# A change to a kernel

A Trainium2 kernel in raw Bass. Each change is traced through the code before it is run; then its result is given, and at the end why.

## The inputs

The reference program's inputs, by name, type and shape:

~~~text
L0_attn_x: float32 [4, 1024, 256]
L0_attn_q_w: float32 [256, 256]
L0_attn_k_w: float32 [256, 256]
L0_attn_v_w: float32 [256, 256]
L0_attn_q_b: float32 [256]
L0_attn_k_b: float32 [256]
L0_attn_v_b: float32 [256]
L0_attn_out_w: float32 [256, 256]
L0_attn_out_b: float32 [256]
L0_ffn_ln1_w: float32 [256]
L0_ffn_ln2_w: float32 [256]
L0_ffn_Wq: float32 [256, 256]
L0_ffn_Wk: float32 [256, 256]
L0_ffn_Wv: float32 [256, 256]
L0_ffn_Wo: float32 [256, 256]
L0_ffn_A: float32 [256, 16]
L0_ffn_B: float32 [16, 1024]
L0_ffn_W_in_base: float32 [1024, 256]
L0_ffn_W_up_base: float32 [1024, 256]
L0_ffn_W_down: float32 [256, 1024]
~~~

## The kernel

This version passes the check below. Parts that the changes do not touch are left out, as marked.

~~~python
from collections import namedtuple
from contextlib import ExitStack
import numpy as np
import concourse.bass as bass
from concourse import mybir
F32 = mybir.dt.float32
BF16 = mybir.dt.bfloat16
F32R = mybir.dt.float32r
ALU = mybir.AluOpType
ACT = mybir.ActivationFunctionType
AX = mybir.AxisListType
P = 128
B, S, D = 4, 1024, 256
H, HD = 16, 16
# ... lines 15 to 19 left out
CT = CH // P
HALVES = S // CH
GH = 4
GROUPS = B * H // GH
GD = GH * HD
NG = H // GH
ST = S // P
VW = 32
PARTS = 3
HALF = P // 2
# ... lines 30 to 35 left out
SLOTS = 2 * STACKS
# ... lines 37 to 50 left out
    def sb(self, name, shape, dt=F32, ctx=None):
        return (ctx or self.ctx).enter_context(self.nc.sbuf_tensor(name, shape, dt))
    def ps(self, name, shape, ctx, dt=F32):
        return ctx.enter_context(self.nc.psum_tensor(name, shape, dt))
    def sem(self, name):
        return self.ctx.enter_context(self.nc.semaphore(name))
def build(nc, a, out):
    with ExitStack() as ctx:
        p = Program(nc, ctx, a, out)
        p.q_scr = [nc.dram_tensor(f"q_scr{n}", (2, B * D, S), F32, kind="Internal").ap() for n in range(2)]
        p.k_scr = [nc.dram_tensor(f"k_scr{n}", (2, B * D, S), F32, kind="Internal").ap() for n in range(2)]
        p.v_scr = [nc.dram_tensor(f"v_scr{n}", (B * HALVES, P, CT * H * VW), F32, kind="Internal").ap() for n in range(2)]
        p.att_scr = [nc.dram_tensor(f"att_scr{n}", (GROUPS, S, GD), F32, kind="Internal").ap() for n in range(2)]
        p.u_scr = nc.dram_tensor("u_scr", (B * S, D), F32, kind="Internal").ap()
        p.zT_scr = nc.dram_tensor("zT_scr", (D, B * S), F32, kind="Internal").ap()
# ... lines 66 to 72 stand in the diff
        p.ks = [p.sb("k0", K_SHAPE, F32R)]
        p.va = [p.sb(f"v{s}", [P, ST, GH, VW]) for s in range(VSETS)]
# ... lines 75 to 81 stand in the diff
        p.ones_in = p.sem("ones_in")
        p.waits_apart = p.sem("waits_apart")
        with nc.Block() as block:
# ... lines 85 to 99 left out
def constants(p, block):
# ... lines 101 to 103 left out
    def load_x(sp, n):
        lo, hi = x_rows[n]
        sp.dma_start(p.x_all[:, lo // P:hi // P, :], p.a["x"][lo:hi, :].rearrange("(t p) c -> p t c", p=P)).then_inc(p.x_in[n], 16)
    p.load_x = load_x
    p.constants_set, p.ident_made, p.rows_clear = p.sem("constants_set"), p.sem("ident_made"), p.sem("rows_clear")
# ... lines 109 to 115 left out
    def _(pool):
        nc.gpsimd.memset(p.eps[:, 0:1], LN_EPS).then_inc(p.constants_set, 1)
        nc.gpsimd.memset(p.eps[:, 1:2], RMS_EPS).then_inc(p.constants_set, 1)
# ... lines 119 to 125 stand in the diff
                                    pattern=[[-1, P]], channel_multiplier=1).then_inc(made, 1)
        for form, step in ((0, -1), (1, 1)):
            nc.gpsimd.affine_select(out=p.causal[:, form, :], in_=p.causal[:, form, :], compare_op=ALU.is_ge, fill=MASKED, base=0,
                                    pattern=[[step, P]], channel_multiplier=-step).then_inc(shaped, 1)
        clear_rows(p, p.qs[0], p.ks[0], p.rows_clear)
    def place_constants(sp):
        sp.wait_ge(p.rows_clear, 2)
        set_ones(p, sp, p.ks[0], p.ones_in)
        sp.wait_ge(shaped, 3)
        for j in range(2):
            for half in range(2):
                to, of = slice(j * HALF, (j + 1) * HALF), slice(half * HALF, (half + 1) * HALF)
                sp.dma_start(p.pick[to, half, :], p.ident_bf[of, :]).then_inc(p.masks_in, 16)
                for form in range(2):
                    sp.dma_start(p.masks[form][to, half, :], p.causal[of, form, :]).then_inc(p.masks_in, 16)
    p.place_constants = place_constants
def clear_rows(p, q, k, done):
    p.nc.gpsimd.memset(q[:].bitcast(F32).rearrange("p c h t -> p (c h t)"), 0.0).then_inc(done, 1)
    p.nc.gpsimd.memset(k[:].bitcast(F32).rearrange("p h t -> p (h t)"), 0.0).then_inc(done, 1)
def set_ones(p, eng, k, done):
# ... lines 146 to 152 stand in the diff
def rows_in(w):
    return w.rearrange("(k p) n -> p k n", p=P)
def load_qk(p, sp, layer, g, q, k):
    for j in range(len(Q_HALVES)):
        load_part(p, sp, layer, g, q, k, j)
def load_part(p, sp, layer, g, q, k, j):
    s, of = g % SLOTS, min(g, GROUPS - 1)
    base, rows = s % 2 * HALF, slice(of * GD, (of + 1) * GD)
    to = slice(base + j * HD, base + (j + 1) * HD)
    for c in range(HALVES):
        sp.dma_start(q[to, c, :, :].bitcast(F32), p.q_scr[layer][Q_HALVES[j], rows, c * CH:(c + 1) * CH].rearrange("(h d) t -> d h t", d=HD)).then_inc(p.qk_in[layer][s], 16)
    sp.dma_start(k[to, :, :].bitcast(F32), p.k_scr[layer][K_HALVES[j], rows, :].rearrange("(h d) t -> d h t", d=HD)).then_inc(p.qk_in[layer][s], 16)
# ... lines 165 to 170 left out
def load_v(p, sp, layer, g):
    s, (b, hg) = g % VSETS, divmod(g, NG)
    for h in range(HALVES):
        sp.dma_start(p.va[s][:, h * CT:(h + 1) * CT, :, :].rearrange("p t h c -> p t (h c)"),
                     p.v_scr[layer][b * HALVES + h].rearrange("p (t n) -> p t n", t=CT)[:, :, hg * GH * VW:(hg + 1) * GH * VW]).then_inc(p.v_in[layer][s], 16)
def store_v(sp, scr, b, h, vout, stored):
    sp.dma_start(scr[bass.ds(b * HALVES + h, 1), :, :].rearrange("o p n -> p (o n)"), vout[:].rearrange("p t h c -> p (t h c)")).then_inc(stored, 16)
def project_rope(p, block):
    nc, a = p.nc, p.a
    with ExitStack() as ctx:
        def sb(name, shape, dt=F32):
            return p.sb("r_" + name, shape, dt, ctx)
        def sem(name):
            return p.sem("r_" + name)
        NAMES = ("v", "q", "qr", "k", "kr")
        w = sb("w", [P, len(NAMES), KC, D])
        w_half = [sb(f"w_{n}", [P, len(NAMES), KC, D], F32R) for n in ("hi", "lo")]
# ... lines 188 to 196 left out
        xnT = [[sb(f"xnT_{n}{h}", [P, KC, CH], F32R) for n in ("hi", "lo")] for h in range(2)]
# ... lines 198 to 260 left out
        def _(pool):
# ... lines 262 to 270 left out
            for j in range(len(NAMES)):
                pool.wait_ge(hi_made, j + 1)
                nc.gpsimd.tensor_tensor(w_half[1][:, j, :, :], w[:, j, :, :], w_half[0][:, j, :, :].bitcast(F32), ALU.subtract).then_inc(lo_made, 1)
# ... lines 274 to 276 left out
        def _(act):
# ... lines 278 to 291 left out
            def round_turned(b, h):
                act.wait_ge(t_done, chunk(b, h) + 1 + AHEAD)
                nc.scalar.copy(xnT[h][0][:], t_ps[:]).then_inc(hi_done, 1)
            def first_part(b, h, u):
# ... lines 296 to 298 left out
                nc.scalar.copy(parts[u][:, 0, :], t_sum[k][:]).then_inc(part_done[0], 1)
# ... lines 300 to 308 left out
            act.wait_ge(p.constants_set, 6)
# ... lines 310 to 313 left out
            for j in range(len(NAMES)):
                nc.scalar.copy(w_half[0][:, j, :, :], w[:, j, :, :]).then_inc(hi_made, 1)
# ... lines 316 to 319 left out
        def _(dve):
# ... lines 321 to 327 left out
            def invert(b, h):
                n = chunk(b, h)
                dve.wait_ge(sd_done, n + 1)
                nc.vector.reciprocal(rstd[h][:], sd[h][:]).then_inc(rstd_done, 1)
                dve.wait_ge(rstd_done, 2 * n + 1)
                nc.vector.scalar_tensor_tensor(shift[h][:], mv[h][:, :, 0], -1.0, rstd[h][:], ALU.mult, ALU.mult).then_inc(rstd_done, 1)
            def rest_turned(b, h):
                dve.wait_ge(hi_done, chunk(b, h) + 1)
                nc.vector.tensor_tensor(xnT[h][1][:], t_ps[:], xnT[h][0][:].bitcast(F32), ALU.subtract).then_inc(lo_done, 1)
            def turn_by_angle(b, h, u):
# ... lines 338 to 341 left out
                nc.vector.scalar_tensor_tensor(t_cos[k][:], pair_ps[k][:, 0, :], bias[:, j, m:m + 1], cos[:, cols],
                                               ALU.add, ALU.mult).then_inc(cos_done, 1)
                nc.vector.scalar_tensor_tensor(t_sin[k][:], pair_ps[k][:, 1, :], bias[:, j + 1, m:m + 1], sin[:, cols],
                                               ALU.add, ALU.mult).then_inc(sin_done, 1)
            def take_rest(b, h, u):
                k, n = u % 2, unit(b, h, u)
                dve.wait_ge(part_done[0], n + 1)
                nc.vector.tensor_tensor(parts[u][:, 1, :], t_sum[k][:], parts[u][:, 0, :].bitcast(F32), ALU.subtract).then_inc(part_done[1], 1)
# ... lines 350 to 389 left out
        def _(pe):
            def turn(b, h):
# ... lines 392 to 439 left out
def attention(p, block, layer, causal, before, behind):
    nc = p.nc
    va, att_scr, qk_in, v_in = p.va, p.att_scr[layer], p.qk_in[layer], p.v_in[layer]
    with ExitStack() as ctx:
        def sb(name, shape, dt=F32):
            return p.sb(f"a{layer}_" + name, shape, dt, ctx)
        def sem(name):
# ... lines 447 to 465 stand in the diff
        def pair_of(g):
            s = g % SLOTS
            return qs[s // 2], ks[s // 2], s % 2 * HALF
        last_copy = pair_of(GROUPS)
# ... lines 470 to 478 left out
        def pieces_of(g, kt, c):
            lo = first_q(kt, c)
            out = []
            if causal and c * CH + lo == kt * P:
                out.append((kt, 0, GH, lo, lo + P))
                lo += P
            if lo < CH:
                n = heads_a_bank(CH - lo)
                rest = [(kt, h, n, lo, CH) for h in range(0, GH, n)]
                out += [rest[h] for h in (0, 2, 1, 3)] if on_both(g, n) else rest
            return out
        def units_of(c):
            out = []
            for qt in range(c * CT, (c + 1) * CT):
                width = (qt + 1) * P if causal else S
                for lo in range(0, width, SLOT * CH):
                    hi = min(lo + SLOT * CH, width)
                    n = 1 if hi - lo > CH else min(GH, SLOT * heads_a_bank(hi - lo))
                    out += [(qt, h, n, lo, hi) for h in range(0, GH, n)]
            return out
        def ring_of(g, c):
            done_before = (g, 0) if c else (g - 1, 1)
            turned = (g + 1, 0) if c else (g, 1)
            units = units_of(c) if g + 1 < GROUPS else []
            tiles = key_tiles(c)
            columns = [GH * (CH - first_q(kt, c)) for kt in tiles]
            area = [n * (hi - lo) for qt, h, n, lo, hi in units]
            out, done, u = [], 0, 0
            for i, kt in enumerate(tiles):
                here = []
                done += columns[i]
                while u < len(units) and sum(area[:u + 1]) <= done:
                    here.append(("max", *units[u]))
                    u += 1
                if i == 0 and g >= 0 and turned[0] < GROUPS:
                    here.insert(1, ("turn", *turned))
                if i == 1 and done_before[0] >= 0:
                    here.append(("out", *done_before))
                if g == GROUPS - 1:
                    here += [("front", n) for n, at in enumerate(behind.FRONT) if at == (c, i)]
                out.append(here)
            assert u == len(units)
            return out
# ... lines 522 to 541 stand in the diff
        def bank_of(number):
            first = slot(number) * SLOT
            return ring[first // 2][:, first % 2:first % 2 + SLOT, :]
        piece_number, step_number, step_end = {}, {}, {}
        for g, c in halves:
            for kt in key_tiles(c):
                step_number[g, c, kt] = len(step_number)
# ... lines 549 to 574 stand in the diff
                if g == 0:
                    load_qk(p, sp, layer, 3, qs[1], ks[1])
                if g:
# ... lines 578 to 586 left out
                if g == NG + 1:
                    for c in range(HALVES):
                        sp.wait_ge(stored[c], 16 * NG)
                    behind.load_first(sp)
            store(GROUPS - 1, 1)
            for c in range(HALVES):
                sp.wait_ge(stored[c], 16 * GROUPS)
# ... lines 594 to 620 stand in the diff
                        number = front_number[behind.FRONT_ACT]
                        act.wait_ge(ring_full, number + 1)
                        behind.act_in_front(act, bank_of(number))
        @block.vector
        def _(dve):
            def maximum(g, number, qt, h, heads, lo, hi):
# ... lines 627 to 629 left out
                dve.wait_ge(ring_full, number + 1)
# ... lines 631 to 634 left out
                elif heads * width == CH:
                    scores = ps[:, 0, :].rearrange("p (n w) -> p n w", w=width)
                else:
                    scores = ps[:, :, 0:width]
# ... lines 639 to 687 stand in the diff
                for half in (form, 1 - form):
                    cols = slice(half * HALF, P) if form == 0 else slice(0, (half + 1) * HALF)
                    rows, first = slice(base, base + HALF), half == form
# ... lines 691 to 694 left out
            def score(g, number, qt, h, heads, first, end):
# ... lines 696 to 701 left out
                for i in range(heads):
                    for lo in range(first, end, CH):
                        hi = min(end, lo + CH)
                        added = diagonal and not filled and hi == end
                        bank, at = ((lo - first) // CH, 0) if width > CH else (i // in_bank, i % in_bank * width)
# ... lines 707 to 717 stand in the diff
                            mask(ps[:, bank, :].rearrange("p (n w) -> p n w", n=in_bank), base, 0, True)
                        last = nc.tensor.matmul(ps[:, bank, at:at + hi - lo], q[rows, qt // CT, h + i, qt % CT * P:(qt % CT + 1) * P], k[rows, h + i, lo:hi],
                                                start=not filled, stop=i % in_bank == in_bank - 1 if filled else not added)
                        if added:
                            last = mask(ps[:, bank, at + hi - lo - P:at + hi - lo].unsqueeze(1), base, 0, False)
                last.then_inc(ring_full, 1)
            def keys_by_queries(g, c, kt):
                for piece in pieces_of(g, kt, c):
                    _, h, heads, lo, hi = piece
                    n, width = piece_number[g, c, piece], hi - lo
                    diagonal = causal and c * CH + lo == kt * P
                    q, k, base = last_copy if on_both(g, heads) and h >= GH // 2 else pair_of(g)
                    rows = slice(base, base + AROWS)
# ... lines 731 to 737 stand in the diff
                            pe.wait_ge(exp_done, n - SB + 1)
                        if diagonal and i == 0:
                            mask(s_ps[n % SB][:].rearrange("p (n w) -> p n w", n=heads), base, 1, True)
                        ps = s_ps[n % SB][:, i * width:(i + 1) * width]
                        last = nc.tensor.matmul(ps, k[rows, h + i, kt * P:(kt + 1) * P], q[rows, c, h + i, lo:hi],
# ... lines 743 to 754 stand in the diff
            def weigh(g, c, kt, queries=None):
                j, (lo, hi) = step_number[g, c, kt], queries or (first_q(kt, c), CH)
                pe.wait_ge(exp_done, step_end[g, c, kt])
                if kt == 0:
                    if g or c:
                        pe.wait_ge(o_copied, HALVES * g + c)
# ... lines 761 to 767 left out
            def ring_work(g, where, entries):
                for entry in entries:
                    number = ring_number[where, entry]
                    kind, *rest = entry
                    if kind == "max":
                        yield from score(g, number, *rest)
                    elif kind == "turn":
# ... lines 775 to 783 stand in the diff
                        yield 0
                        turn_out(*rest, number)
            def begin(products):
                return [products, next(products, None)]
# ... lines 788 to 835 left out
            pe.wait_ge(p.ones_in, 16 * 2)
# ... lines 837 to 851 left out
        last_bank, last_o = ring[0][:, 0, :], o_ps[:]
        def scored(eng):
            eng.wait_ge(s_full, len(piece_number))
        def last_copy_o(act):
            act.wait_ge(pv_done, steps_until(GROUPS - 1, 1))
# ... lines 857 to 863 stand in the diff
        def last_divide(dve):
            o_t = last_bank.rearrange("p (n c) -> p n c", c=VW)
            dve.wait_ge(ring_full, last_out + 1)
            dve.wait_ge(stored[1], 16 * (GROUPS - 1))
            p.nc.vector.reciprocal(rden[1][:], o_t[:, :, HD]).then_inc(rden_done, 1)
            dve.wait_ge(rden_done, HALVES * GROUPS)
# ... lines 870 to 876 stand in the diff
        def buffers_free(eng):
            for c in range(HALVES):
                eng.wait_ge(stored[c], 16 * GROUPS)
        return Ended(ring_read, pieces_read, buffers_free, scored, last_copy_o, last_turn, last_divide)
def load_attention(sp, scr, b, h, att, loaded):
    for hg in range(NG):
        sp.dma_start(att[:, :, hg * GD:(hg + 1) * GD],
                     scr[bass.ds(b * NG + hg, 1), h * CH:(h + 1) * CH, :].rearrange("o (t p) c -> p (o t) c", p=P)).then_inc(loaded, 16)
def tile_of(x, n):
    return x[:, bass.ds(n, 1), :].rearrange("p o c -> p (o c)")
class ProjectionInputs:
    def __init__(self, p, lasting):
        def sb(name, shape):
            return p.sb("f_" + name, shape, F32, lasting)
# ... lines 891 to 903 left out
        self.loaded, self.scaled = p.sem("f_w_loaded"), p.sem("f_w_scaled")
    def prepare(self, pool):
        nc, a = self.p.nc, self.p.a
        for n, t in self.w.items():
# ... lines 908 to 913 stand in the diff
            for kc in range(KC):
                t = self.w[name][:, kc, :]
# ... lines 916 to 921 stand in the diff
    def load_first(self, sp):
        for h in range(HALVES):
# ... lines 924 to 926 left out
    def front_products(self, pe, n, ps):
# ... lines 928 to 935 left out
        else:
            rows = ps.rearrange("p k (t c) -> p (k t) c", c=D)
            for t in range(CT):
                for kc in range(KC):
                    yield D
# ... lines 941 to 947 stand in the diff
        else:
# ... lines 949 to 955 stand in the diff
            for t in range(CT):
                nc.vector.bn_aggr(self.mv[0][0][:, t, :], self.stats[0][0][:, t, :]).then_inc(self.mv_done[0], 1)
def project_ffn(p, block, inputs, before):
    nc = p.nc
    with ExitStack() as ctx:
        def sb(name, shape, dt=F32):
            return p.sb("f_" + name, shape, dt, ctx)
        def sem(name):
            return p.sem("f_" + name)
# ... lines 965 to 1056 left out
        def _(act):
# ... lines 1058 to 1071 left out
            def front_copy(b, h):
                act.wait_ge(att_turned, chunk(b, h) + 1 + AHEAD)
                nc.scalar.copy(attT[h][:], attT_ps[:]).then_inc(attT_done, 1)
            def split(b, h, i):
                k, n = i % 2, unit(b, h, i)
                act.wait_ge(parts_free[i], 16 * (chunk(b, h) + 1))
                act.wait_ge(unit_done, n + 1)
                nc.scalar.copy(parts[i][:, 0, :], unit_ps[k][:]).then_inc(part_done[0], 1)
            def step(b, h, norms, front):
                act.wait_ge(zT_free[h], 16 * (b + 1))
                act.wait_ge(z_turned, chunk(b, h) + 1 + AHEAD)
                nc.scalar.copy(zT[h][:], zT_ps[:]).then_inc(zT_done, 1)
# ... lines 1084 to 1108 left out
        def _(dve):
# ... lines 1110 to 1118 left out
            def invert(b, h, j):
                n = chunk(b, h)
                dve.wait_ge(sd_done[j], n + 1)
                nc.vector.reciprocal(rstd[j][h][:], sd[j][h][:]).then_inc(rstd_done[j], 1)
            def take_y(b, h):
# ... lines 1124 to 1126 left out
                nc.vector.tensor_tensor(y[h][:], row_ps[:], obias[:].unsqueeze(1).broadcast_to([P, CT, D]), ALU.add).then_inc(y_done, 1)
                dve.wait_ge(y_done, n + 2)
                moments(b, h, 0, lambda tile, t: y[h][:, t, :], None)
            def norm_y(b, h):
# ... lines 1131 to 1133 left out
                for t in range(CT):
                    nc.vector.tensor_scalar(yn[h][:, t, :], y[h][:, t, :], mv[0][h][:, t, 0:1], rstd[0][h][:, t:t + 1],
                                            ALU.subtract, ALU.mult).then_inc(yn_done, 1)
            def norm_x1(b, h):
# ... lines 1138 to 1140 left out
                nc.vector.tensor_tensor(scaled[h][:], mv[1][h][:, :, 1], rstd[1][h][:], ALU.mult).then_inc(scaled_done, 1)
                dve.wait_ge(scaled_done, n + 1)
                nc.vector.tensor_tensor(square[h][:], scaled[h][:], rstd[1][h][:], ALU.mult).then_inc(square_done, 1)
                dve.wait_ge(u_free[h], 16 * (b + 1))
                for t in range(CT):
                    nc.vector.tensor_scalar(u[h][:, t, :], tile_of(p.x_all, n * CT + t), mv[1][h][:, t, 0:1],
                                            rstd[1][h][:, t:t + 1], ALU.subtract, ALU.mult).then_inc(u_done, 1)
            def take_rest(b, h, i):
                k, n = i % 2, unit(b, h, i)
                dve.wait_ge(part_done[0], n + 1)
                nc.vector.tensor_tensor(parts[i][:, 1, :], unit_ps[k][:], parts[i][:, 0, :].bitcast(F32), ALU.subtract).then_inc(part_done[1], 1)
            def step(b, h, norms, front):
# ... lines 1153 to 1158 left out
                nc.vector.tensor_copy(vout[h][:, :, :, 0:HD], row_ps[:].rearrange("p t (h c) -> p t h c", c=HD)).then_inc(v_copied, 1)
# ... lines 1160 to 1183 left out
        def _(pe):
            def turn(ps, src, done):
# ... lines 1186 to 1188 left out
                last.then_inc(done, 1)
# ... lines 1190 to 1193 left out
            def by_tokens(srcT, weight, done):
# ... lines 1195 to 1198 left out
                last.then_inc(done, 1)
# ... lines 1200 to 1246 left out
class FfnWeights:
    def __init__(self, p, lasting, passing):
        def sb(name, shape, dt=F32, ctx=lasting):
            return p.sb("g_" + name, shape, dt, ctx)
        self.p = p
        shapes = {"gate": [P, KC, F], "up": [P, KC, F], "down": [P, FC, D], "a": [P, KC, P]}
        self.hi = {n: sb(f"hi_{n}", shape, F32R) for n, shape in shapes.items()}
        self.lo = {n: sb(f"lo_{n}", shape, F32R) for n, shape in shapes.items()}
# ... lines 1255 to 1261 left out
        self.whole = sb("whole", [P, KC * F])
# ... lines 1263 to 1274 left out
        self.loaded, self.stepped = p.sem("g_w_loaded"), p.sem("g_w_stepped")
# ... lines 1276 to 1278 left out
    def prepare(self, pool):
        nc, a, whole = self.p.nc, self.p.a, self.whole
        def step(instruction):
            self.steps += 1
            instruction.then_inc(self.stepped, 1)
            pool.wait_ge(self.stepped, self.steps)
# ... lines 1285 to 1299 stand in the diff
        self.split(step, "a", whole[:, 0:KC * P])
# ... lines 1301 to 1313 stand in the diff
    FRONT_ACT = 3
    def front_products(self, pe, n, ps):
        nc = self.p.nc
# ... lines 1317 to 1328 left out
        else:
            for kc in range(KC):
                yield CH
                last = nc.tensor.matmul(ps[:, 0, :], self.woa[:, kc, :], self.attT[:, kc, :], start=kc == 0, stop=kc == KC - 1)
# ... lines 1333 to 1339 stand in the diff
        elif n <= KC:
            self.ready(dve)
# ... lines 1342 to 1348 stand in the diff
        nc.vector.tensor_copy(parts, mod).then_inc(self.modh_first, 1)
        dve.wait_ge(self.modh_first, n + 1)
        nc.vector.tensor_tensor(mod, mod, parts, ALU.subtract).then_inc(self.modh_second, 1)
# ... lines 1352 to 1355 left out
        nc.vector.tensor_tensor(parts[Q3, :], mod[Q3, :], mid[Q3, :], ALU.subtract).then_inc(self.modh_packed, 1)
# ... lines 1357 to 1365 left out
    def split(self, step, name, whole):
        hi, lo = (t[name][:].rearrange("p k n -> p (k n)") for t in (self.hi, self.lo))
        step(self.p.nc.gpsimd.tensor_copy(hi, whole))
        step(self.p.nc.gpsimd.tensor_tensor(lo, whole, hi.bitcast(F32), ALU.subtract))
    def products(self, name):
        hi, lo = self.hi[name], self.lo[name]
        return ((hi, 0), (hi, 1), (lo, 0))
def feed_forward(p, block, w, before):
    nc = p.nc
    with ExitStack() as ctx:
        def sb(name, shape, dt=F32):
            return p.sb("g_" + name, shape, dt, ctx)
        def sem(name):
            return p.sem("g_" + name)
        v_set = [t[:].rearrange("p t h c -> p (t h c)") for t in p.va]
        zT = [[sb(f"zT_{n}{h}", [P, KC, CH], F32R) for n in ("hi", "lo")] for h in range(2)]
# ... lines 1382 to 1439 left out
        def _(pool):
            def z_lo(b, h):
                pool.wait_ge(z_hi_done, chunk(b, h) + 1)
                nc.gpsimd.tensor_tensor(zT[h][1][:], whole_zT[h], zT[h][0][:].bitcast(F32), ALU.subtract).then_inc(z_lo_done, 1)
            def step(this, following):
                b, h = this
                for f in range(FC):
# ... lines 1447 to 1449 left out
                    nc.gpsimd.tensor_tensor(hidden[1][:, f, :], product[f % 2], hidden[0][:, f, :].bitcast(F32), ALU.subtract).then_inc(hidden_done, 1)
# ... lines 1451 to 1459 left out
        def _(act):
            def z_hi(b, h):
                act.wait_ge(chunk_in[h], 16 * C_LOADS * (b + 1))
                nc.scalar.copy(zT[h][0][:], whole_zT[h]).then_inc(z_hi_done, 1)
# ... lines 1464 to 1468 left out
            def round_hidden(b, h, f):
# ... lines 1470 to 1473 left out
                nc.scalar.copy(hidden[0][:, f, :], product[f % 2]).then_inc(hi_done, 1)
            def turned(b, h):
                act.wait_ge(t_done, chunk(b, h) + 1)
                nc.scalar.copy(attT, t_ps[:]).then_inc(attT_done, 1)
# ... lines 1478 to 1499 left out
        def _(dve):
            def modulate(b, h):
                n = chunk(b, h)
                dve.wait_ge(mod_done, n + 1)
                nc.vector.scalar_tensor_tensor(mod, mod, MOD_SCALE, t_ps[:, 1, :], ALU.mult, ALU.mult).then_inc(modh_done, 1)
                dve.wait_ge(modh_done, n + 2)
                w.pack(dve, n, h)
            def step(this, following):
                b, h = this
                c = chunk(b, h)
                for f in range(FC):
# ... lines 1511 to 1514 left out
                    nc.vector.tensor_tensor(product[f % 2], silu[f % 2], up_ps[f % 2][:], ALU.mult).then_inc(product_done, 1)
# ... lines 1516 to 1532 left out
                for t in range(CT):
                    nc.vector.tensor_scalar(m[:, t, :], m[:, t, :], mv[:, t, 0:1], rstd[:, t:t + 1], ALU.subtract, ALU.mult).then_inc(mn_done, 1)
# ... lines 1535 to 1547 left out
        def _(pe):
            def turn(b, h):
# ... lines 1550 to 1606 left out
def constant_arrays():
# ... lines 1608 to 1614 left out
    turned = np.arange(D) // HD * HD + (np.arange(D) % HD + half) % HD
# ... lines 1616 to 1622 left out
def kernel(**inputs):
# ... lines 1624 to 1631 left out
    cos, sin, turned = constant_arrays()
# ... lines 1633 to 1655 left out
~~~

## The check

Each version is built for the chip and then run in the instruction-level simulator with its race detector on. The run must end, and the outputs must be finite and agree with the reference within bounds. A version can fail by a data race, a semaphore race, a deadlock, NaN or inf, wrong values, a read of memory that it has not written, or a refusal by the build. The simulator fills memory that was never written with NaN and refuses most reads of bytes that still belong to an earlier tile.

## Change 1, to the kernel above

~~~diff
--- before.py
+++ after.py
@@ -66,7 +66,7 @@
         p.ident = p.sb("ident", [P, P])
         p.pick = p.sb("pick", [P, 2, P], BF16)
         p.masks = [p.sb(f"mask{n}", [P, 2, P], BF16) for n in range(2)]
-        p.ones = p.sb("ones", [2, HALF])
+        p.minus = p.sb("minus", [2, HALF])
         p.eps = p.sb("eps", [P, 2])
         p.x_all = p.sb("x_all", [P, B * ST, D])
         p.qs = [p.sb("q0", Q_SHAPE, F32R)]
@@ -75,7 +75,7 @@
         p.qk_in = [[p.sem(f"qk_in{n}_{s}") for s in range(SLOTS)] for n in range(2)]
         p.v_in = [[p.sem(f"v_in{n}_{s}") for s in range(VSETS)] for n in range(2)]
         p.row_max = [p.sb(f"rmax{j}", [P, HALVES, GH, CT]) for j in range(2)]
-        p.neg_max = [p.sb(f"negmax{c}", [GH * CT, 2, P], F32R) for c in range(HALVES)]
+        p.max_parts = [p.sb(f"maxparts{c}", [GH * CT, 2, P], F32R) for c in range(HALVES)]
         p.o_sb = [p.sb(f"o{c}", [P, CH]) for c in range(HALVES)]
         p.rden = [p.sb(f"rden{c}", [P, CT * GH]) for c in range(HALVES)]
         p.o_out = [p.sb(f"oout{c}", [P, CT * GH, HD]) for c in range(HALVES)]
@@ -119,7 +119,7 @@
         nc.gpsimd.memset(p.ident[:], 0.0).then_inc(p.constants_set, 1)
         nc.gpsimd.memset(p.ident_bf[:], 0.0).then_inc(p.constants_set, 1)
         nc.gpsimd.memset(p.causal[:], 0.0).then_inc(p.constants_set, 1)
-        nc.gpsimd.memset(p.ones[:], 1.0).then_inc(p.constants_set, 1)
+        nc.gpsimd.memset(p.minus[:], -1.0).then_inc(p.constants_set, 1)
         pool.wait_ge(p.constants_set, 6)
         for m, made in ((p.ident, p.ident_made), (p.ident_bf, shaped)):
             nc.gpsimd.affine_select(out=m[:], in_=m[:], compare_op=ALU.not_equal, fill=1.0, base=0,
@@ -146,7 +146,7 @@
     for j in range(2):
         rows = slice(j * HALF + SROWS, j * HALF + AROWS)
         eng.dma_start(k[rows, :, :].bitcast(F32).rearrange("o h (r c) -> o (h r) c", c=HALF),
-                      p.ones[:].unsqueeze(1).broadcast_to([2, 2 * GH * ST, HALF])).then_inc(done, 16)
+                      p.minus[:].unsqueeze(1).broadcast_to([2, 2 * GH * ST, HALF])).then_inc(done, 16)
 def wait_apart(p, eng, sem, value):
     eng.wait_ge(sem, value)
     eng.sem_inc(p.waits_apart, 1)
@@ -447,19 +447,19 @@
             return p.sem(f"a{layer}_" + name)
         qs, ks = ([first, sb(n, shape, F32R)] for n, first, shape in (("q", p.qs[0], Q_SHAPE), ("k", p.ks[0], K_SHAPE)))
         probs = [sb(f"p{j}", [P, GH, CH]) for j in range(2)]
-        row_max, neg_max, o_sb, rden, o_out = p.row_max, p.neg_max, p.o_sb, p.rden, p.o_out
+        row_max, max_parts, o_sb, rden, o_out = p.row_max, p.max_parts, p.o_sb, p.rden, p.o_out
         ring = [p.ps(f"a{layer}_ring{j}", [P, 2, CH], ctx) for j in range(2)]
         SLOT = 1 if causal else 2
         RING = 4 // SLOT
         rest_max = sb("rest_max", [P, GH, CT]) if causal else None
         s_ps = [p.ps(f"a{layer}_s{j}", [P, CH], ctx) for j in range(3)]
         o_ps = p.ps(f"a{layer}_o_ps", [P, CH], ctx)
-        rows_clear = sem("rows_clear")
         ring_full, ring_free = sem("ring_full"), sem("ring_free")
         rest_done = sem("rest_done") if causal else None
-        neg_hi_done, neg_in = sem("neg_hi_done"), [sem(f"neg_in{c}") for c in range(HALVES)]
+        split_done, placed = sem("split_done"), [sem(f"placed{c}") for c in range(HALVES)]
         s_full, exp_done, pv_done = sem("s_full"), sem("exp_done"), sem("pv_done")
-        o_copied, rden_done, ones_in = sem("o_copied"), sem("rden_done"), sem("ones_in")
+        o_copied, divided, rden_done = sem("o_copied"), sem("divided"), sem("rden_done")
+        turned_free = sem("turned_free")
         stored = [sem(f"stored{c}") for c in range(HALVES)]
         LOADS = 3 * len(Q_HALVES)
         SB = len(s_ps)
@@ -522,20 +522,23 @@
         halves = [(g, c) for g in range(GROUPS) for c in range(HALVES)]
         first_ring = [("max", *u) for u in units_of(0)] + [("max", *u) for u in units_of(1)]
         first_ring.insert(len(units_of(0)) + 1, ("turn", 0, 0))
-        ring_number, ring_end, turn_after = {}, {}, {}
-        n_ring = 0
-        for entry in first_ring:
-            ring_number[-1, entry] = n_ring
-            n_ring += 1
-        turn_after[0, 0], turn_after[0, 1] = len(units_of(0)), n_ring
-        for g, c in halves:
-            for here in ring_of(g, c):
-                for entry in here:
-                    ring_number[(g, c), entry] = n_ring
-                    n_ring += 1
+        ring_number, turn_after = {}, {}
+        read = []
+        taken = copied = 0
+        for where in [-1] + halves:
+            for entry in first_ring if where == -1 else sum(ring_of(*where), []):
+                ring_number[where, entry] = len(read)
+                if entry[0] in ("turn", "out"):
+                    copied += 1
+                    read.append((turned_free, copied))
+                else:
+                    taken += 1
+                    read.append((ring_free, taken))
                     if entry[0] == "max":
-                        turn_after[g + 1, c] = n_ring
-        last_out = n_ring
+                        c = entry[1] // CT
+                        turn_after[0 if where == -1 else where[0] + 1, c] = taken
+        last_out = len(read)
+        read.append((ring_free, taken + 1))
         front_number = {entry[1]: n for (where, entry), n in ring_number.items() if entry[0] == "front"}
         def slot(number):
             return (number - last_out) % RING
@@ -549,26 +552,32 @@
                 for piece in pieces_of(g, kt, c):
                     piece_number[g, c, piece] = len(piece_number)
                 step_end[g, c, kt] = len(piece_number)
+        def turn_number(g, c):
+            where = -1 if (g, c) == halves[0] else (g - 1, 1) if c == 0 else (g, 0)
+            return ring_number[where, ("turn", g, c)]
+        def out_number(g, c):
+            return ring_number[(g + 1, 0) if c else (g, 1), ("out", g, c)]
         def steps_until(g, c):
             return step_number[g, c, key_tiles(c)[-1]] + 1
         @block.sync
         def _(sp):
             def place_max(g, c):
-                where = (-1, ("turn", g, c)) if (-1, ("turn", g, c)) in ring_number else ((g - 1, 1) if c == 0 else (g, 0), ("turn", g, c))
-                sp.wait_ge(ring_free, ring_number[where] + 1)
+                sp.wait_ge(split_done, 2 * (HALVES * g + c + 1))
                 for q, _, base in [pair_of(g)] + ([last_copy] if g == GROUPS - 1 else []):
                     for j in range(2):
                         sp.dma_start(q[base + SROWS + j:base + SROWS + j + 1, c, :, :].bitcast(F32).rearrange("o h (t q) -> o (h t) q", q=P),
-                                     neg_max[c][:, j, :].bitcast(F32)).then_inc(neg_in[c], 16)
+                                     max_parts[c][:, j, :].bitcast(F32)).then_inc(placed[c], 16)
             def store(g, c):
-                at = ((g + 1, 0) if c else (g, 1), ("out", g, c))
-                sp.wait_ge(ring_free, (ring_number[at] if at in ring_number else last_out) + 1)
+                if (g, c) != halves[-1]:
+                    sp.wait_ge(divided, HALVES * g + c + 1)
+                else:
+                    sp.wait_ge(*read[last_out])
                 sp.dma_start(att_scr[g, c * CH:(c + 1) * CH, :].rearrange("(t p) c -> p t c", p=P),
                              o_out[c][:].rearrange("p (t h) c -> p t (h c)", h=GH)).then_inc(stored[c], 16)
             place_max(0, 0)
             before.buffers(sp)
-            sp.wait_ge(rows_clear, 2)
-            set_ones(p, sp, ks[1], ones_in)
+            sp.wait_ge(p.rows_clear, 2 * (layer + 2))
+            set_ones(p, sp, ks[1], p.ones_in)
             load_qk(p, sp, layer, 2, qs[1], ks[1])
             for g in range(GROUPS):
                 place_max(g, 1)
@@ -594,27 +603,67 @@
         @block.gpsimd
         def _(pool):
             before.buffers(pool)
-            clear_rows(p, qs[1], ks[1], rows_clear)
-            behind.prepare(pool)
+            def split(g, c):
+                whole, hi, lo = max_parts[c][:, 1, :].bitcast(F32), max_parts[c][:, 0, :], max_parts[c][:, 1, :]
+                n = 2 * (HALVES * g + c)
+                pool.wait_ge(*read[turn_number(g, c)])
+                nc.gpsimd.tensor_copy(hi, whole).then_inc(split_done, 1)
+                pool.wait_ge(split_done, n + 1)
+                nc.gpsimd.tensor_tensor(lo, whole, hi.bitcast(F32), ALU.subtract).then_inc(split_done, 1)
+            def divide(g, c):
+                o_t = o_sb[c][:].rearrange("p (n c) -> p n c", c=VW)
+                pool.wait_ge(rden_done, HALVES * g + c + 1)
+                if g:
+                    pool.wait_ge(stored[c], 16 * g)
+                nc.gpsimd.tensor_tensor(o_out[c][:], o_t[:, :, 0:HD], rden[c][:].unsqueeze(2).to_broadcast([P, CT * GH, HD]),
+                                        ALU.mult).then_inc(divided, 1)
+            clear_rows(p, qs[1], ks[1], p.rows_clear)
+            split(0, 0)
+            portions = behind.prepare(pool)
+            for g, c in halves:
+                for kind, *of in sum(ring_of(g, c), []):
+                    if kind == "turn":
+                        split(*of)
+                    elif kind == "out":
+                        divide(*of)
+                if c:
+                    next(portions, None)
+            assert next(portions, None) is None
         @block.scalar
         def _(act):
-            def exps(g, c, kt):
+            def exps(g, c, kt, between=None):
                 j = step_number[g, c, kt]
                 if j >= 2:
                     act.wait_ge(pv_done, j - 1)
-                for piece in pieces_of(g, kt, c):
+                for i, piece in enumerate(pieces_of(g, kt, c)):
                     _, h, heads, lo, hi = piece
                     n = piece_number[g, c, piece]
                     act.wait_ge(s_full, n + 1)
                     nc.scalar.activation(probs[j % 2][:, h:h + heads, lo:hi], s_ps[n % SB][:, 0:heads * (hi - lo)].rearrange("p (n w) -> p n w", n=heads),
                                          ACT.Exp, scale=SCALE).then_inc(exp_done, 1)
+                    if between and i == between[0]:
+                        copy_turned(*between[1:])
+            def copy_turned(kind, g, c):
+                number = turn_number(g, c) if kind == "turn" else out_number(g, c)
+                act.wait_ge(ring_full, number + 1)
+                if kind == "turn":
+                    if g:
+                        act.wait_ge(placed[c], 32 * g)
+                    nc.scalar.copy(max_parts[c][:, 1, :].bitcast(F32), bank_of(number)[0:GH * CT, 0, 0:P]).then_inc(turned_free, 1)
+                else:
+                    nc.scalar.copy(o_sb[c][:], bank_of(number)[:, 0, :]).then_inc(turned_free, 1)
             def copy_o(g, c):
                 act.wait_ge(pv_done, steps_until(g, c))
+                if g:
+                    act.wait_ge(divided, HALVES * (g - 1) + c + 1)
                 nc.scalar.copy(o_sb[c][:], o_ps[:]).then_inc(o_copied, 1)
             before.buffers(act)
+            copy_turned("turn", 0, 0)
             for g, c in halves:
+                turned = {entry[0]: entry for here in ring_of(g, c) for entry in here if entry[0] in ("turn", "out")}
                 for i, kt in enumerate(key_tiles(c)):
-                    exps(g, c, kt)
+                    exps(g, c, kt, (2, *turned["turn"]) if i == 0 and "turn" in turned else
+                         (0, *turned["out"]) if i == 2 and "out" in turned else None)
                     if i == 0 and (g or c):
                         copy_o(*((g, 0) if c else (g - 1, 1)))
                     if g == GROUPS - 1 and behind.FRONT_ACT is not None and behind.FRONT[behind.FRONT_ACT] == (c, i):
@@ -639,49 +688,37 @@
                 if causal and (qt, h, heads, lo, hi) == units_of(1)[-1]:
                     nc.vector.tensor_reduce(out, scores, AX.X, ALU.max).then_inc(rest_done, 1)
                     dve.wait_ge(rest_done, g + 1)
-                    dve.wait_ge(ring_free, number)
+                    dve.wait_ge(ring_free, read[number][1] - 1)
                     both = row_max[g % 2][:, 1, :, :]
                     nc.vector.tensor_tensor(both, both, rest_max[:], ALU.max).then_inc(ring_free, 1)
                 else:
                     nc.vector.tensor_reduce(out, scores, AX.X, ALU.max).then_inc(ring_free, 1)
-            def negate(g, c, number):
-                ps = bank_of(number)[0:GH * CT, 0, 0:P]
-                dve.wait_ge(ring_full, number + 1)
+            def invert(g, c):
+                o_t = o_sb[c][:].rearrange("p (n c) -> p n c", c=VW)
+                dve.wait_ge(*read[out_number(g, c)])
                 if g:
-                    dve.wait_ge(neg_in[c], 32 * g)
-                nc.vector.tensor_scalar(neg_max[c][:, 0, :], ps, -1.0, None, ALU.mult).then_inc(neg_hi_done, 1)
-                dve.wait_ge(neg_hi_done, HALVES * g + c + 1)
-                nc.vector.scalar_tensor_tensor(neg_max[c][:, 1, :], ps, -1.0, neg_max[c][:, 0, :].bitcast(F32),
-                                               ALU.mult, ALU.subtract).then_inc(ring_free, 1)
-            def divide(g, c, number):
-                o_t = bank_of(number)[:, 0, :].rearrange("p (n c) -> p n c", c=VW)
-                dve.wait_ge(ring_full, number + 1)
-                if g:
-                    dve.wait_ge(stored[c], 16 * g)
+                    dve.wait_ge(divided, HALVES * (g - 1) + c + 1)
                 nc.vector.reciprocal(rden[c][:], o_t[:, :, HD]).then_inc(rden_done, 1)
-                dve.wait_ge(rden_done, HALVES * g + c + 1)
-                nc.vector.tensor_tensor(o_out[c][:], o_t[:, :, 0:HD], rden[c][:].unsqueeze(2).to_broadcast([P, CT * GH, HD]),
-                                        ALU.mult).then_inc(ring_free, 1)
             def take(g, where, entry):
                 number = ring_number[where, entry]
                 kind, *rest = entry
                 if kind == "max":
                     maximum(g, number, *rest)
-                elif kind == "turn":
-                    negate(*rest, number)
-                elif kind == "front":
+                else:
                     dve.wait_ge(ring_full, number + 1)
                     if number == front_number[0]:
                         dve.wait_ge(pv_done, steps_until(GROUPS - 2, 1))
-                    behind.take_front(dve, *rest, bank_of(number), ring_free, number)
-                else:
-                    divide(*rest, number)
+                    behind.take_front(dve, *rest, bank_of(number), ring_free, read[number][1] - 1)
             for entry in first_ring:
-                take(0, -1, entry)
+                if entry[0] == "max":
+                    take(0, -1, entry)
             for g, c in halves:
-                for here in ring_of(g, c):
+                for i, here in enumerate(ring_of(g, c)):
+                    if i == 3 and (g or c):
+                        invert(*((g, 0) if c else (g - 1, 1)))
                     for entry in here:
-                        take(g + 1, (g, c), entry)
+                        if entry[0] in ("max", "front"):
+                            take(g + 1, (g, c), entry)
         @block.tensor
         def _(pe):
             def mask(ps, base, form, opens):
@@ -707,11 +744,11 @@
                         yield hi - lo
                         if qt == h == i == lo == 0:
                             if g == 2:
-                                pe.wait_ge(ones_in, 16 * 2)
+                                pe.wait_ge(p.ones_in, 16 * 2 * (layer + 2))
                             pe.wait_ge(qk_in[g % SLOTS], 16 * LOADS * (g // SLOTS + 1))
                         if i == 0 and lo == first:
                             if number >= RING:
-                                pe.wait_ge(ring_free, number - RING + 1)
+                                pe.wait_ge(*read[number - RING])
                             else:
                                 before.ring(pe, slot(number) * SLOT // 2)
                         if filled and i % in_bank == 0:
@@ -731,7 +768,7 @@
                     for i in range(heads):
                         yield width
                         if kt == 0 and i == 0 and piece == pieces_of(g, kt, c)[0]:
-                            pe.wait_ge(neg_in[c], 32 * (g + 1 if g < GROUPS - 1 else g + 2))
+                            pe.wait_ge(placed[c], 32 * (g + 1 if g < GROUPS - 1 else g + 2))
                             if g == GROUPS - 1 and c == 0:
                                 pe.wait_ge(qk_in[GROUPS % SLOTS], 16 * LOADS * (GROUPS // SLOTS + 1))
                         if i == 0 and n >= SB:
@@ -743,12 +780,13 @@
                                                 start=not diagonal, stop=not diagonal or i == heads - 1)
                     last.then_inc(s_full, 1)
             def turn_max(g, c, number):
-                pe.wait_ge(ring_free, max(turn_after[g, c], number - RING + 1))
+                pe.wait_ge(ring_free, turn_after[g, c])
+                pe.wait_ge(*read[number - RING])
                 nc.tensor.transpose(bank_of(number)[0:GH * CT, 0, 0:P], row_max[g % 2][:, c, :, :].rearrange("p h t -> p (h t)"),
                                     p.ident[:]).then_inc(ring_full, 1)
             def turn_out(g, c, number):
                 pe.wait_ge(o_copied, HALVES * g + c + 1)
-                pe.wait_ge(ring_free, number - RING + 1)
+                pe.wait_ge(*read[number - RING])
                 for t in range(CT):
                     last = nc.tensor.transpose(bank_of(number)[:, 0, t * P:(t + 1) * P], o_sb[c][:, t * P:(t + 1) * P], p.ident[:])
                 last.then_inc(ring_full, 1)
@@ -775,9 +813,9 @@
                         yield 0
                         turn_max(*rest, number)
                     elif kind == "front":
-                        pe.wait_ge(ring_free, number - RING + 1)
+                        pe.wait_ge(*read[number - RING])
                         if rest[0]:
-                            pe.wait_ge(ring_free, front_number[rest[0] - 1] + 1)
+                            pe.wait_ge(*read[front_number[rest[0] - 1]])
                         last = yield from behind.front_products(pe, *rest, bank_of(number))
                         last.then_inc(ring_full, 1)
                     else:
@@ -857,7 +895,7 @@
             p.nc.scalar.copy(o_sb[1][:], last_o).then_inc(o_copied, 1)
         def last_turn(pe):
             pe.wait_ge(o_copied, HALVES * GROUPS)
-            pe.wait_ge(ring_free, last_out - RING + 1)
+            pe.wait_ge(*read[last_out - RING])
             for t in range(CT):
                 last = p.nc.tensor.transpose(last_bank[:, t * P:(t + 1) * P], o_sb[1][:, t * P:(t + 1) * P], p.ident[:])
             last.then_inc(ring_full, 1)
@@ -870,7 +908,8 @@
             p.nc.vector.tensor_tensor(o_out[1][:], o_t[:, :, 0:HD], rden[1][:].unsqueeze(2).to_broadcast([P, CT * GH, HD]),
                                       ALU.mult).then_inc(ring_free, 1)
         def ring_read(pe, j):
-            pe.wait_ge(ring_free, last_out if j else last_out + 1)
+            for number in range(last_out - RING + 1, last_out if j else last_out + 1):
+                pe.wait_ge(*read[number])
         def pieces_read(pe):
             pe.wait_ge(exp_done, len(piece_number))
             pe.wait_ge(o_copied, len(halves))
@@ -908,6 +947,7 @@
             pool.dma_start(t[:], rows_in(a["w_" + n])).then_inc(self.loaded, 16)
         pool.dma_start(self.ln1[:], a["ln1"]).then_inc(self.loaded, 16)
         pool.dma_start(self.obias[:], a["out_bias"]).then_inc(self.loaded, 16)
+        yield
         pool.wait_ge(self.loaded, 16 * 6)
         done = 0
         for name in ("q2", "k2", "v2"):
@@ -916,6 +956,7 @@
                 nc.gpsimd.tensor_scalar(t, t, self.ln1[:, kc:kc + 1], None, ALU.mult).then_inc(self.scaled, 1)
                 done += 1
                 pool.wait_ge(self.scaled, done)
+            yield
     def ready(self, eng):
         eng.wait_ge(self.loaded, 16 * 6)
         eng.wait_ge(self.scaled, 3 * KC)
@@ -941,7 +982,7 @@
                     last = nc.tensor.matmul(rows[:, t, :], self.attT[0][:, kc, t * P:(t + 1) * P], self.w["out"][:, kc, :],
                                             start=kc == 0, stop=kc == KC - 1)
         return last
-    def take_front(self, dve, n, ps, ring_free, number):
+    def take_front(self, dve, n, ps, ring_free, taken):
         nc = self.p.nc
         if n == 0:
             nc.vector.tensor_copy(self.attT[0][:], ps).then_inc(ring_free, 1)
@@ -949,7 +990,7 @@
             self.ready(dve)
             rows = ps.rearrange("p k (t c) -> p (k t) c", c=D)
             nc.vector.tensor_tensor(self.y[0][:], rows, self.obias[:].unsqueeze(1).broadcast_to([P, CT, D]), ALU.add).then_inc(ring_free, 1)
-            dve.wait_ge(ring_free, number + 1)
+            dve.wait_ge(ring_free, taken + 1)
             for t in range(CT):
                 nc.vector.bn_stats(self.stats[0][0][:, t, :], self.y[0][:, t, :]).then_inc(self.stats_done[0], 1)
             dve.wait_ge(self.stats_done[0], CT)
@@ -1285,15 +1326,17 @@
         loads = [(self.o[:], rows_in(a["w_o"])), (self.a_in[:], rows_in(a["a"])), (self.ln2[:], a["ln2"]), (self.masks[:], a["b_masks"])]
         for t, src in loads:
             pool.dma_start(t, src).then_inc(self.loaded, 16)
-        pool.wait_ge(self.loaded, 16 * len(loads))
         for j, n in enumerate(("gate", "up", "down")):
             src = rows_in(a["w_" + n])
             pool.dma_start(whole[:].rearrange("p (k n) -> p k n", k=src.shape[1]), src).then_inc(self.loaded, 16)
+            yield
             pool.wait_ge(self.loaded, 16 * (len(loads) + j + 1))
             if n != "down":
                 for kc in range(KC):
                     step(nc.gpsimd.tensor_scalar(whole[:, kc * F:(kc + 1) * F], whole[:, kc * F:(kc + 1) * F], self.ln2[:, kc:kc + 1], None, ALU.mult))
+                yield
             self.split(step, n, whole[:])
+        yield
         step(nc.gpsimd.tensor_copy(self.a[:], self.a_in[:].unsqueeze(2).broadcast_to([P, KC, REPS, R])))
         for kc in range(KC):
             step(nc.gpsimd.tensor_scalar(whole[:, kc * P:(kc + 1) * P], self.a[:, kc, :, :].rearrange("p r c -> p (r c)"), self.ln2[:, kc:kc + 1], None, ALU.mult))
@@ -1301,13 +1344,16 @@
         rep, rest, part = whole[:, 0:F], whole[:, F:2 * F], self.b_part
         for j in range(REPS):
             pool.dma_start(rep[j * R:(j + 1) * R, :], a["b"]).then_inc(self.loaded, 16)
+        yield
         pool.wait_ge(self.loaded, 16 * (len(loads) + 3 + REPS))
         step(nc.gpsimd.tensor_copy(part[0], rep))
         step(nc.gpsimd.tensor_tensor(rest, rep, part[0], ALU.subtract))
         step(nc.gpsimd.tensor_copy(part[1], rest))
         step(nc.gpsimd.tensor_tensor(part[2], rest, part[1], ALU.subtract))
+        yield
         for j in range(PARTS):
             step(nc.gpsimd.tensor_scalar(part[j], part[j], self.masks[:, j:j + 1], None, ALU.mult))
+        yield
         step(nc.gpsimd.tensor_tensor(part[0], part[0], part[1], ALU.add))
         step(nc.gpsimd.tensor_tensor(self.b[:], part[0], part[2], ALU.add))
     FRONT = ((0, 0), (0, 2), (0, 3), (1, 3))
@@ -1333,7 +1379,7 @@
         return last
     def act_in_front(self, act, ps):
         self.p.nc.scalar.activation(self.mod, ps[:, 0, :], ACT.Tanh).then_inc(self.mod_done, 1)
-    def take_front(self, dve, n, ps, ring_free, number):
+    def take_front(self, dve, n, ps, ring_free, taken):
         nc = self.p.nc
         if n == 0:
             nc.vector.tensor_copy(self.woa.rearrange("p k n -> p (k n)"), ps[:, 0, 0:KC * P]).then_inc(ring_free, 1)
@@ -1342,7 +1388,7 @@
             nc.vector.tensor_copy(self.attT[:, n - 1, :], ps[:, 0, :]).then_inc(ring_free, 1)
         else:
             dve.wait_ge(self.mod_done, 1)
-            dve.wait_ge(ring_free, number)
+            dve.wait_ge(ring_free, taken)
             dve.sem_inc(ring_free, 1)
     def pack(self, dve, n, h):
         nc, parts, mod, mid = self.p.nc, self.modh_parts[h], self.mod, self.modh_mid
~~~

### Trace

1. Hunks in order.
 - `p.ones` becomes `p.minus` [2, HALF], memset to -1.0.
 - `p.neg_max` becomes `p.max_parts`, same shape and dtype.
 - `set_ones` sources `p.minus`.
 - In `attention`, the local `rows_clear` and `ones_in` give way to `p.rows_clear` and `p.ones_in`. New semaphores are `split_done`, `placed`, `divided` and `turned_free`.
 - The ring count becomes `read[number]`, a (semaphore, value) pair.
 - `place_max` and `store` wait on the pool.
 - The pool gains `split` and `divide`, and `prepare` becomes a generator.
 - Scalar gains `copy_turned`, which writes `max_parts` and `o_sb`.
 - Vector loses `negate` and `divide` and gains `invert`.
 - PE waits become `*read[...]`; `last_turn` and `ring_read` follow.
 - `take_front` takes `taken`; both `prepare` bodies get `yield`.

2. Sign. Formerly -max sat against rows of ones; now +max sits against rows of -1. `hi` is the rounded max and `lo = whole - hi`, so -1·(hi+lo) = -max. `split` writes `lo` over `whole` elementwise, after waiting `split_done >= n + 1` for the copy. Values agree.

3. `rows_clear`. The constants add 2, then each layer's `clear_rows` adds 2: 4 in layer 0, 6 in layer 1. `2 * (layer + 2)` gives 4 and 6. Only the pool increments it.

4. `ones_in`. Each `set_ones` adds 32: 32, 64, 96. The wait at g == 2 is `16 * 2 * (layer + 2)`, 64 then 96. Could the older `pe.wait_ge(p.ones_in, 16 * 2)` be met by increments of the layer-0 set? That set is issued after `place_max(0, 0)`, which waits for `split_done`, hence `turned_free`, hence the PE's turn (0,0). If the PE's 32-wait comes before the first ring, the two sets are ordered. If it comes after, an increment of the second set could stand in for one of the first. The deciding lines (788 to 835 and 837 to 851) are left out, so this remains a possibility only.

5. Ring counts, causal: SLOT 1, RING 4. `units_of(0)` has 1+2+4+4 = 11 units, so the turn (0,0) is number 12. `turn_after[0, 0]` is 11 maxima taken, and the turn's own entry is (`turned_free`, 1). Number 13 gets (`ring_free`, 13), because one of the earlier 13 numbers was a turn. Each "max" or "front" still increments `ring_free` once, and each turn or out increments `turned_free` once on Scalar. The last entry is (`ring_free`, taken + 1), matching `last_divide`. With `j` unset `ring_read` covers the last RING numbers, and with `j` set all of these but `last_out`; earlier ones were already waited for by the PE when their slots were reused.

6. `take_front` receives `read[number][1] - 1`, so `taken + 1` is its own increment and `taken` all before it. Exact.

7. Scalar order against pool order. Within one half, `turn` is at i = 0 and `out` at i = 1 of the ring; Scalar takes them after piece 2 of kt 0 and piece 0 of the third tile. The first tile has at least 4 pieces (5 on the causal diagonal), so index 2 exists, and even causal c = 0 has four tiles, so i = 2 and Vector's i = 3 exist. The pool walks the same order. `invert` at i = 3 needs only Scalar's copy from i = 2. No cycle appears in the printed lines.

8. `max_parts` reuse. Scalar waits `placed[c] >= 32 * g` before overwriting part 1; two DMAs of 16 per group give exactly 32·g. The pool's write of part 0 follows `turned_free`. Closed by that wait. The new pool operands are all SBUF, as the GpSimd ban on PSUM in the Trainium skill's PSUM page requires; Scalar performs the PSUM reads.

9. `prepare`. `next(portions, None)` runs once per group, 16 times. ProjectionInputs has 1 + 3 yields. FfnWeights has 2 + 2 + 1, one before "a", and three around "b": 9. Both generators finish by the tenth call, before the fronts of group 15. The dropped wait for the four small loads is subsumed by `16 * (len(loads) + j + 1)` at j = 0, which is all five loads. Each `step` waits before `whole` is loaded again.

10. `o_sb` now has more readers. Formerly only the PE transposes read it, and the divided output came from PSUM. Now Scalar puts the turned result back in `o_sb[c]`; Vector's `invert` reads it, then the pool's `divide`. In the main loop `copy_o(g, c)` waits `divided >= HALVES * (g - 1) + c + 1`: for (1,0) that is 1, for (15,0) it is 29, which is `divide(14, 0)`. `rden` is guarded by the same value, and `o_out` by `stored`.

11. The last half is not copied by `copy_o`. The loop's call for half (g, c) copies its predecessor, so (15,0) is the last. (15,1) is copied by `last_copy_o`: `act.wait_ge(pv_done, steps_until(GROUPS - 1, 1))` followed directly by `p.nc.scalar.copy(o_sb[1][:], last_o)`. The diff adds no wait there. `o_sb[1]` then still holds the turned (14,1), whose reader is `divide(14, 1)`, the 30th increment of `divided`.

12. Does another path carry `divided >= 30` to Scalar before that write?
 - Scalar's own last wait on `divided` is 29.
 - `copy_turned("out", 15, 0)` waits only for `ring_full`.
 - Vector's `invert(15, 0)` waits 2·14 + 0 + 1 = 29.
 - The last split, (15,1), comes at i = 0 of half (15,0), ahead of `divide(14, 1)` in the pool, so the keys' wait on `placed[1]` does not cover it.
 - `prepare` has ended before group 15, so the fronts' readiness does not cover it.
 - `store(14, 1)` waits for 30, but the printed consumer of that store is `last_divide` with `stored[1] >= 16 * 15`, on Vector, after the last turn, which itself needs this copy.
 - `buffers_free` wants all 16 stores, including the one depending on this copy, so it cannot stand before it.
 - `pv_done` comes from the PE, whose printed waits in group 15 do not depend on the 30th division.

13. A pool instruction that runs late can therefore still be reading `o_sb[1]` while Scalar overwrites it. The Trainium skill's architecture page says the engines run in parallel and synchronize only through semaphores. The elapsed work of a whole half makes the overlap unlikely but does not order it. `rden[1]` and `o_out[1]` are safe in `last_divide` through `stored[1]`.

14. Weighing. The unguarded overwrite of `o_sb[1]` in `last_copy_o` against the pool's `divide(14, 1)` is the firm finding and would be reported as a data race in the first attention layer. The shared `ones_in` is a second, earlier candidate as a semaphore race, but it depends on unseen line order. Unseen waits by the caller of `last_copy_o` could still close the first. The forecast is a data race.

Verdict before the run: it fails with a data race (chance of passing: 22 in 100).

### Result

The version failed with a data race.

~~~text
RaceCondition: Single-core race (core 0)
WRITE(o1) without proper synchronization with prior op READ(o1) which is DVE instruction #737, but this WRITE is only synchronized with DVE instructions through #736.
Prior Instruction I-5623 : DVE Reciprocal wait:S[a0_divided]>=28 out=[dt.float32@rden1_set:[[16, 128], [1, 16]]] in=[dt.float32@o1_set+16:[[512, 128], [32, 16]]]  update:S[a0_rden_done]++1
Current Instruction I-12707 : ACT TensorCopy wait:S[a0_pv_done]>=256 out=[dt.float32@o1_set:[[512, 128], [1, 512]]] in=[dt.float32@a0_o_ps_set:[[512, 128], [1, 512]]]  update:S[a0_o_copied]++1
~~~

## Trying a fix

Steps 11 to 13 found the unguarded write: I-12707 is `last_copy_o`. The message names I-5623, the reciprocal of `invert(14, 1)` (`divided` >= 28), reading `o1`. Waiting for `divided` >= 30 orders this read, through `rden_done`, and the pool's. The main loop's `copy_o` already waits.

~~~diff
--- before.py
+++ after.py
@@ -893,4 +893,5 @@
         def last_copy_o(act):
             act.wait_ge(pv_done, steps_until(GROUPS - 1, 1))
+            act.wait_ge(divided, HALVES * (GROUPS - 1))
             p.nc.scalar.copy(o_sb[1][:], last_o).then_inc(o_copied, 1)
         def last_turn(pe):
~~~

`HALVES * (GROUPS - 1)` is 30, which `divide(14, 1)` supplies after waiting for the reciprocal through `rden_done`. Neither needs the last copy, so no printed cycle arises, and both layers share the helper. `rden` and `o_out` keep their guards. The run stopped in the first layer, so a later fault may be hidden; left-out lines around `ones_in` and the second layer's start remain the risk. A pass is likelier than not. Chance of passing: 83 in 100.

The patched version passed the check.

The pass confirms that the wait for 30 closes the reported pair, with `rden_done` carrying Vector's read through the pool's `divide(14, 1)`; the patched version was not run on a chip. This is a cure that adds only needed order: the last copy can no longer overlap that division, and nothing else of the change is given up. The forecast's doubts about left-out lines did not come true. The printed code shows no second place to mend.

## Why change 1 failed

The rule comes from the message: a compute instruction's write must be synchronized with every earlier read of the same bytes by another engine. Before the change `o_sb` had only the PE transposes as readers, and `pv_done`, raised by later PE work, was enough for `last_copy_o`.

On a chip nothing else printed orders the two. The Trainium skill's architecture page calls unsynced concurrent access to the same memory a real hazard, so a late reader could take wrong values, though more than half a group's work lies between (not run).

The trace in hindsight. The forecast was right, and step 11 decided it: `last_copy_o` has only the `pv_done` wait. Two steps are incomplete to the point of being false. Step 11 says of the turned (14,1) "whose reader is `divide(14, 1)`"; it has two readers, and the message names the other, which step 12 never followed although step 10 had listed `invert`. Step 7 says that `invert` "needs only Scalar's copy from i = 2", but for g > 0 it also waits for `divided`; the patched version keeps that wait and ends, so it closes no cycle. By the printed lines the Pool pair was equally unordered, but the run stopped at the DVE pair. The `ones_in` doubt of step 4 rested on left-out lines; the patched version keeps those waits and passes, so the checker finds no race there.

To carry over. When a buffer gains readers on other engines, list every write to it, the special-cased last one outside the loop included, and see that each is ordered after the new reads. A compute write that no earlier wait or barrier orders after another engine's read needs a wait of its own, as `last_copy_o` did; `copy_turned` needs none on `divided`, because it comes on Scalar after the `copy_o` that waited.
